# A change to a kernel

A Trainium2 kernel in Tile for eight cores. Each change is traced through the code before it is run; then its result is given, and at the end why.

## The inputs

From the reference program:

~~~python
kernel_name = 'mk_seq_postln_d2_jaxref_r8_9a316b'
~~~

The reference program's inputs, by name, type and shape, before any split over the cores:

~~~text
L0_attn_x: bfloat16 [16, 256, 128]
L0_attn_q_w: bfloat16 [16, 64, 128]
L0_attn_q_b: bfloat16 [16, 1, 64]
L0_attn_k_w: bfloat16 [16, 64, 128]
L0_attn_k_b: bfloat16 [16, 1, 64]
L0_attn_v_w: bfloat16 [16, 64, 128]
L0_attn_v_b: bfloat16 [16, 1, 64]
L0_attn_l_w: bfloat16 [128, 1024]
L0_attn_l_b: bfloat16 [1, 128]
L0_ffn_gate_w: bfloat16 [64, 128]
L0_ffn_gate_bias: bfloat16 [64]
L0_ffn_Wg: bfloat16 [64, 88, 128]
L0_ffn_Wu: bfloat16 [64, 88, 128]
L0_ffn_Wd: bfloat16 [64, 128, 88]
L0_ffn_Sg: bfloat16 [176, 128]
L0_ffn_Su: bfloat16 [176, 128]
L0_ffn_Sd: bfloat16 [128, 176]
L1_attn_wq: bfloat16 [128, 128]
L1_attn_bq: bfloat16 [128]
L1_attn_wk: bfloat16 [128, 128]
L1_attn_bk: bfloat16 [128]
L1_attn_wv: bfloat16 [128, 128]
L1_attn_bv: bfloat16 [128]
L1_attn_wo: bfloat16 [128, 128]
L1_attn_bo: bfloat16 [128]
L1_attn_rot_cos: bfloat16 [512, 4]
L1_attn_rot_sin: bfloat16 [512, 4]
L1_ffn_CB: bfloat16 [128, 128]
L1_ffn_SCB: bfloat16 [128]
L1_ffn_bias: bfloat16 [128]
~~~

## The kernel

This version passes the check below.

~~~python
import contextlib
import numpy as np
import ml_dtypes
import concourse.bass as bass
from concourse import mybir
BF = mybir.dt.bfloat16
F32 = mybir.dt.float32
AF = mybir.ActivationFunctionType
OP = mybir.AluOpType
AX = mybir.AxisListType
def input_shard_spec():
    return {"L0_attn_x": (("core_a", "core_b", "hbm"), None, None)}
def _consts():
    ident = np.eye(128, dtype=np.float32)
    sel = np.zeros((128, 4, 128), np.float32)
    for eg in range(4):
        for p in range(128):
            sel[eg * 16 + p // 8, eg, p] = 1.0
    p = np.arange(128)
    kmask = np.zeros((128, 64), np.float32)
    kmask[:] = (((p % 32) // 8)[:, None] == (np.arange(64) // 16)[None, :])
    vmask = np.zeros((128, 32), np.float32)
    vmask[:] = (((p % 64) // 16)[:, None] == (np.arange(32) // 8)[None, :])
    rep8 = (np.arange(128)[None, :] % 8 == p[:, None]).astype(np.float32)
    hsel = np.zeros((128, 4, 128), np.float32)
    for g in range(4):
        for h in range(4):
            hsel[g * 4 + h, g, (p % 64) // 16 == h] = 1.0
    cen = np.eye(128, dtype=np.float32) - 1.0 / 128.0
    return np.concatenate([ident, sel.reshape(128, 512), kmask, vmask, rep8, cen, hsel.reshape(128, 512)], axis=1)
def kernel(tc, ins, outs):
    nc = tc.nc
    out = outs[0]
    PE, DVE, ACT, POOL, SP = nc.tensor, nc.vector, nc.scalar, nc.gpsimd, nc.sync
    cst_d = nc.inline_tensor(_consts().astype(ml_dtypes.bfloat16), name="cst_bf")
    id32_d = nc.inline_tensor(np.eye(128, dtype=np.float32), name="cst_id32")
    with (
        tc.sbuf_pool(name="w", bufs=1) as W,
        tc.sbuf_pool(name="work", bufs=2) as S,
        tc.psum_pool(name="ps", bufs=4) as PS,
        tc.psum_pool(name="pm", bufs=2) as PM,
        tc.psum_pool(name="pacc", bufs=2) as PA,
        contextlib.ExitStack() as stack,
        tc.manual_schedule(),
    ):
        def wt(shape, name, d=BF):
            return W.tile(shape, d, name=name)
        def mm(name="mm", d=F32):
            return PM.tile([128, 2048 // (4 if d == F32 else 2)], d, name=name, tag="mm")
        def sb(name="s"):
            return PS.tile([128, 512], F32, name=name, tag="s")
        x_d = ins["L0_attn_x"]
        xT = wt([128, 512], "xT")
        wkT = wt([128, 1024], "wkT")
        wqT = wt([128, 1024], "wqT")
        wvT = wt([128, 1024], "wvT")
        kb = wt([128, 8], "kb")
        vb = wt([128, 1024], "vb")
        cst = wt([128, 128 + 512 + 64 + 32 + 128 + 128 + 512], "cst")
        ident = cst[:, 0:128]
        sel = cst[:, 128:640].rearrange("p (g q) -> p g q", g=4)
        kmask = cst[:, 640:704]
        vmask = cst[:, 704:736]
        rep8 = cst[:, 736:864]
        cen = cst[:, 864:992]
        hsel = cst[:16, 992:1504].rearrange("p (g q) -> p g q", g=4)
        id32 = wt([128, 128], "id32", F32)
        xtok = wt([128, 4, 128], "xtok")
        def hpd(k):
            return ins[k][:, :, :].rearrange("h p d -> (h p) d")
        def bload(eng, key, n, name, pool=None):
            t = (pool or wt)([128, n], name)
            eng.dma_start(out=t[:], in_=ins[key][:, :].flatten().partition_broadcast(128)
                          if len(ins[key].shape) == 2 else ins[key][:].partition_broadcast(128))
            return t
        wdn = [wt([128, 16, 88], f"wdn{g}") for g in range(4)]
        lwT = wt([128, 8, 128], "lwT")
        gwT = wt([128, 64], "gwT")
        sgT = wt([128, 176], "sgT")
        suT = wt([128, 176], "suT")
        wgT = [wt([128, 128, 11], f"wgT{g}") for g in range(4)]
        wuT = [wt([128, 128, 11], f"wuT{g}") for g in range(4)]
        sdn = wt([128, 176], "sdn")
        def load_wdn(g):
            SP.dma_start(out=wdn[g][:], in_=ins["L0_ffn_Wd"][g * 16:(g + 1) * 16].rearrange("e h i -> h e i"))
        POOL.dma_start(out=kb[:], in_=ins["L0_attn_k_b"][:, :, :].flatten().rearrange("(a q) -> q a", q=128))
        mhalf = wt([128, 2], "mhalf", F32)
        POOL.memset(mhalf[:], -0.5)
        SP.dma_start_transpose(xT[:], x_d[:, :, :].rearrange("b s d -> (b s) d"))
        SP.dma_start_transpose(wkT[:], hpd("L0_attn_k_w"))
        SP.dma_start_transpose(wqT[:], hpd("L0_attn_q_w"))
        SP.dma_start_transpose(wvT[:], hpd("L0_attn_v_w"))
        SP.dma_start(out=vb[:], in_=ins["L0_attn_v_b"][:, :, :].flatten().partition_broadcast(128))
        POOL.dma_start(
            out=xtok[:].rearrange("p (b i) d -> p b (i d)", b=2),
            in_=x_d[:, :, :].rearrange("b (p i) d -> p b (i d)", i=2))
        lb = bload(POOL, "L0_attn_l_b", 128, "lb")
        POOL.dma_start(out=id32[:], in_=id32_d[:, :])
        gb = bload(POOL, "L0_ffn_gate_bias", 64, "gb")
        SP.dma_start(out=cst[:], in_=cst_d[:, :])
        load_wdn(0)
        SP.dma_start_transpose(lwT[:], ins["L0_attn_l_w"][:, :])
        SP.dma_start_transpose(gwT[:], ins["L0_ffn_gate_w"][:, :])
        SP.dma_start_transpose(sgT[:], ins["L0_ffn_Sg"][:, :])
        SP.dma_start_transpose(suT[:], ins["L0_ffn_Su"][:, :])
        SP.dma_start(out=sdn[:], in_=ins["L0_ffn_Sd"][:, :])
        for g in range(4):
            SP.dma_start_transpose(wgT[g][:].rearrange("d p a -> d (p a)"),
                                   ins["L0_ffn_Wg"][g * 16:(g + 1) * 16].rearrange("e i d -> (e i) d"))
            SP.dma_start_transpose(wuT[g][:].rearrange("d p a -> d (p a)"),
                                   ins["L0_ffn_Wu"][g * 16:(g + 1) * 16].rearrange("e i d -> (e i) d"))
            if g < 3:
                load_wdn(g + 1)
        sq = {}
        for k in ("wk", "wq", "wv", "wo"):
            sq[k] = wt([128, 128], k + "T1")
            SP.dma_start_transpose(sq[k][:], ins["L1_attn_" + k][:, :])
        cbT0 = wt([128, 128], "cbT0")
        SP.dma_start_transpose(cbT0[:], ins["L1_ffn_CB"][:, :])
        xr = wt([128, 4, 128], "xr", F32)
        POOL.tensor_tensor(xr[:], xtok[:], lb[:].unsqueeze(1).to_broadcast([128, 4, 128]), op=OP.add)
        dmy = wt([128, 1], "dmy", F32)
        wdT = [wt([128, 11, 128], f"wdT{g}") for g in range(4)]
        sdT = wt([128, 2, 128], "sdT")
        def prep_wd(k):
            tp = mm("wdp", BF)
            if k == 6:
                for s in range(2):
                    PE.transpose(tp[:88, s * 128:(s + 1) * 128], sdn[:, s * 88:(s + 1) * 88], ident)
                DVE.tensor_copy(sdT[:88].rearrange("p s h -> p (s h)"), tp[:88, :256])
                return
            idx = list(range(k * 8, min(k * 8 + 8, 44)))
            for n, t in enumerate(idx):
                g, a = divmod(t, 11)
                PE.transpose(tp[:, n * 128:(n + 1) * 128],
                             wdn[g][:].rearrange("h e i -> h (e i)")[:, a:1408:11], ident)
            n0 = 0
            while n0 < len(idx):
                g, a = divmod(idx[n0], 11)
                n1 = n0
                while n1 < len(idx) and idx[n1] // 11 == g:
                    n1 += 1
                DVE.tensor_copy(wdT[g][:, a:a + n1 - n0, :],
                                tp[:, n0 * 128:n1 * 128].rearrange("p (a h) -> p a h", h=128))
                n0 = n1
        P1 = {}
        def load_l1():
            P1["bo"] = bload(SP, "L1_attn_bo", 128, "bo")
            P1["scb"] = bload(SP, "L1_ffn_SCB", 128, "scb")
            P1["fb"] = bload(SP, "L1_ffn_bias", 128, "fb")
            P1["bocol"] = wt([128, 1], "bocol")
            SP.dma_start(out=P1["bocol"][:], in_=ins["L1_attn_bo"][:].unsqueeze(1))
            P1["won"] = wt([128, 128], "won")
            SP.dma_start(out=P1["won"][:], in_=ins["L1_attn_wo"][:, :])
            bvr = P1["bvr"] = wt([128, 64], "bvr")
            r8 = P1["r8"] = wt([8, 34], "r8")
            SP.dma_start(out=r8[:, 0:16], in_=ins["L1_attn_bq"][:].rearrange("(c d) -> d c", d=8))
            SP.dma_start(out=r8[:, 16:32], in_=ins["L1_attn_bk"][:].rearrange("(c d) -> d c", d=8))
            for two in range(2):
                SP.dma_start(out=r8[two:8:2, 32:33], in_=ins["L1_attn_rot_cos"][256].unsqueeze(1))
                SP.dma_start(out=r8[two:8:2, 33:34], in_=ins["L1_attn_rot_sin"][256].unsqueeze(1))
            for half in range(2):
                SP.dma_start(
                    out=bvr[half * 64:(half + 1) * 64, :].rearrange("p (j d) -> p j d", d=8),
                    in_=ins["L1_attn_bv"][:].rearrange("(j c d) -> c j d", c=2, d=8)[half].partition_broadcast(64))
            csd = P1["csd"] = wt([128, 8], "csd")
            SP.dma_start(out=csd[:, 0:4], in_=ins["L1_attn_rot_cos"][256].partition_broadcast(128))
            SP.dma_start(out=csd[:, 4:8], in_=ins["L1_attn_rot_sin"][256].partition_broadcast(128))
        load_l1()
        wks = wt([128, 16, 4, 8], "wks")
        wqs = wt([128, 16, 4, 8], "wqs")
        MB = wt([128, 16, 64], "MB")
        cbT = wt([128, 128], "cbT")
        W2 = wt([128, 128], "W2")
        WO2 = wt([128, 128], "WO2")
        eps = wt([128, 1], "eps", F32)
        POOL.memset(eps[:], 1e-5)
        r8s = wt([128, 34], "r8s", F32)
        bqr = r8s[:, 0:16]
        def prep_l1():
            sq2 = wt([128, 8], "sq2", F32)
            csd = P1["csd"]
            POOL.tensor_tensor(sq2[:], csd[:], csd[:], op=OP.mult)
            c2 = wt([128, 4], "c2", F32)
            POOL.tensor_tensor(c2[:], sq2[:, 0:4], sq2[:, 4:8], op=OP.add)
            kscale = wt([128, 4], "kscale", F32)
            POOL.tensor_scalar(kscale[:], c2[:], float(1.0 / np.sqrt(8.0)), None, op0=OP.mult)
            wk_sc = wt([128, 128], "wk_sc")
            POOL.tensor_tensor(
                wk_sc[:].rearrange("m (c k two) -> m c k two", c=16, two=2),
                sq["wk"][:].rearrange("m (c k two) -> m c k two", c=16, two=2),
                kscale[:].unsqueeze(1).unsqueeze(3).to_broadcast([128, 16, 4, 2]), op=OP.mult)
            POOL.tensor_copy(wks[:], wk_sc[:].rearrange("m (c d) -> m c d", d=8).unsqueeze(2).to_broadcast([128, 16, 4, 8]))
            POOL.tensor_copy(wqs[:], sq["wq"][:].rearrange("m (c d) -> m c d", d=8).unsqueeze(2).to_broadcast([128, 16, 4, 8]))
            r8p = mm("r8p")
            PE.matmul(r8p[:, :34], rep8[:8], P1["r8"][:], start=True, stop=True)
            DVE.tensor_copy(r8s[:], r8p[:, :34])
            cq2 = wt([128, 2], "cq2", F32)
            POOL.tensor_tensor(cq2[:], r8s[:, 32:34], r8s[:, 32:34], op=OP.mult)
            krow = wt([128, 1], "krow", F32)
            POOL.tensor_tensor(krow[:], cq2[:, 0:1], cq2[:, 1:2], op=OP.add)
            bks = wt([128, 16], "bks", F32)
            POOL.tensor_scalar(bks[:], r8s[:, 16:32], krow[:], float(1.0 / np.sqrt(8.0)), op0=OP.mult, op1=OP.mult)
            POOL.tensor_tensor(MB[:], kmask.unsqueeze(1).to_broadcast([128, 16, 64]),
                               bks[:].unsqueeze(2).to_broadcast([128, 16, 64]), op=OP.mult)
            sc127 = wt([128, 128], "sc127", F32)
            POOL.tensor_scalar(sc127[:], P1["scb"][:], 1.0 / 127.0, None, op0=OP.mult)
            POOL.tensor_tensor(cbT[:], cbT0[:], sc127[:], op=OP.mult)
        def prep_w2():
            wp = mm("wp")
            PE.matmul(wp[:, :128], cen, cbT[:], start=True, stop=False)
            PE.matmul(wp[:, :128], cen, ident, start=False, stop=True)
            ACT.activation(W2[:], wp[:, :128], AF.Copy)
            wp2 = mm("wp2")
            PE.matmul(wp2[:, :128], P1["won"][:], W2[:], start=True, stop=True)
            ACT.activation(WO2[:], wp2[:, :128], AF.Copy)
        def layernorm(zp, res, y):
            z = S.tile([128, 2, 128], F32, name="z")
            DVE.tensor_tensor(z[:], zp, res, op=OP.add)
            st = S.tile([128, 2, 6], F32, name="st")
            mv = S.tile([128, 2, 2], F32, name="mv")
            for i in range(2):
                DVE.bn_stats(st[:, i, :], z[:, i, :])
            for i in range(2):
                DVE.bn_aggr(mv[:, i, :], st[:, i, :])
            ve = S.tile([128, 2], F32, name="ve")
            POOL.tensor_scalar(ve[:], mv[:, :, 1], 1e-5, None, op0=OP.add)
            rs = S.tile([128, 2], F32, name="rs")
            POOL.tensor_tensor(rs[:], ve[:], mhalf[:], op=OP.pow)
            for i in range(2):
                DVE.tensor_scalar(y[:, i, :], z[:, i, :], mv[:, i, 0:1], rs[:, i:i + 1],
                                  op0=OP.subtract, op1=OP.mult)
        every = wt([128, 2, 8, 256], "every")
        mine = wt([128, 2, 256], "mine")
        ccs = []
        col = contextlib.ExitStack()
        def enter_collective():
            ccs.append(col.enter_context(
                tc.collective(replica_groups=[list(range(8))], shared_outs=[every[:]], sems=2)))
        DEN_LO, DEN_HI = 1.0e-15, 1.0e25
        N_OK = 128 * 576
        ok = wt([128, 576], "ok")
        den0s = wt([128, 64], "den0s", F32)
        ones = wt([128, 1], "ones")
        POOL.memset(ones[:], 1.0)
        total = wt([1, 1], "total", F32)
        total_i = wt([1, 1], "total_i", mybir.dt.int32)
        def in_range(eng, flag, v, lo, hi):
            n = flag.shape[1]
            le = S.tile([128, n], BF, name=f"le{n}")
            eng.tensor_scalar(le[:], v, hi, None, op0=OP.is_le)
            if eng is DVE:
                DVE.scalar_tensor_tensor(flag, v, lo, le[:], op0=OP.is_ge, op1=OP.mult)
            else:
                ge = S.tile([128, n], BF, name=f"ge{n}")
                eng.tensor_scalar(ge[:], v, lo, None, op0=OP.is_ge)
                eng.tensor_tensor(flag, ge[:], le[:], op=OP.mult)
        def count_ok():
            cp = mm("count")
            PE.matmul(cp[:1, 0:256], ones[:], ok[:, 64:320], start=True, stop=False)
            PE.matmul(cp[:1, 0:256], ones[:], ok[:, 320:576], start=False, stop=False)
            PE.matmul(cp[:1, 0:64], ones[:], ok[:, 0:64], start=False, stop=True)
            junk = S.tile([1, 256], F32, name="junk")
            ACT.activation(junk[:], cp[:1, 0:256], AF.Copy, accum_out=total[:])
            POOL.tensor_copy(total_i[:], total[:])
        def forward(safe):
            def prep(f, *a):
                if not safe:
                    f(*a)
            l0 = contextlib.ExitStack()
            W0 = l0.enter_context(tc.sbuf_pool(name="l0", bufs=1))
            def w0(shape, name, d=BF):
                return W0.tile(shape, d, name=name)
            V = w0([128, 4, 1024], "V")
            qT = w0([128, 8, 512], "qT")
            kT = w0([128, 8, 512], "kT")
            den0 = wt([128, 2, 8, 2, 2], "den0", F32)
            rden0 = wt([128, 2, 8, 2, 2], "rden0", F32)
            ctxT = w0([128, 8, 512], "ctxT")
            x1 = wt([128, 4, 128], "x1", F32)
            x1T = wt([128, 512], "x1T")
            x1Tl = wt([128, 512], "x1Tl")
            def proj_qk(hp):
                kp = mm()
                PE.matmul(kp[:], wkT[:, hp * 128:(hp + 1) * 128], xT[:], start=True, stop=True)
                DVE.tensor_scalar(kT[:, hp, :], kp[:], kb[:, hp:hp + 1], None, op0=OP.add)
                qp = mm()
                PE.matmul(qp[:], wqT[:, hp * 128:(hp + 1) * 128], xT[:], start=True, stop=True)
                if hp < 2 or hp % 2:
                    ACT.activation(qT[:, hp, :], qp[:], AF.Copy)
                else:
                    DVE.tensor_copy(qT[:, hp, :], qp[:])
            def proj_v(tt, half):
                vp = mm()
                PE.matmul(vp[:], xT[:, tt * 128:(tt + 1) * 128], wvT[:, half * 512:(half + 1) * 512], start=True, stop=True)
                DVE.tensor_tensor(V[:, tt, half * 512:(half + 1) * 512], vp[:], vb[:, half * 512:(half + 1) * 512], op=OP.add)
            def scores(b, hp):
                E = W0.tile([128, 2, 2, 256], BF, name="E", bufs=6)
                sps = [sb("s0"), sb("s1")]
                for kt in range(2):
                    for hl in range(2):
                        r = slice(hl * 64, hl * 64 + 64)
                        c0 = b * 256 + kt * 128
                        PE.matmul(sps[hl][:, kt * 256:(kt + 1) * 256], kT[r, hp, c0:c0 + 128],
                                  qT[r, hp, b * 256:(b + 1) * 256], start=True, stop=True)
                if safe:
                    mx = W0.tile([128, 2, 2], F32, name="mx", bufs=2)
                    nmx = W0.tile([128, 2, 2], F32, name="nmx", bufs=2)
                    for hl in range(2):
                        DVE.tensor_reduce(mx[:, hl], sps[hl][:].rearrange("p (k q) -> p k q", k=2), axis=AX.X, op=OP.max)
                    DVE.tensor_scalar(nmx[:], mx[:], -0.125, None, op0=OP.mult)
                for hl in range(2):
                    for kt in range(2):
                        ACT.activation(E[:, hl, kt, :], sps[hl][:, kt * 256:(kt + 1) * 256], AF.Exp,
                                       bias=nmx[:, hl, kt:kt + 1] if safe else 0.0,
                                       scale=0.125, accum_out=den0[:, b, hp, kt, hl:hl + 1])
                return E
            cps = {}
            def scale_v(b, hp):
                DVE.reciprocal(rden0[:, b, hp], den0[:, b, hp])
                vs = W0.tile([128, 2, 2, 64], BF, name="vs", bufs=5)
                POOL.tensor_tensor(
                    vs[:], V[:, 2 * b:2 * b + 2, hp * 128:(hp + 1) * 128].rearrange("p k (h e) -> p k h e", h=2),
                    rden0[:, b, hp].unsqueeze(3).to_broadcast([128, 2, 2, 64]), op=OP.mult)
                return vs
            def ctx(b, hp, E, vs):
                if hp % 2 == 0:
                    cps[b] = PA.tile([128, 512], F32, name="cp", tag="acc")
                cp = cps[b]
                for kt in range(2):
                    for hl in range(2):
                        PE.matmul(cp[hl * 64:hl * 64 + 64, (hp % 2) * 256:(hp % 2) * 256 + 256], vs[:, kt, hl, :],
                                  E[:, hl, kt, :], start=(kt == 0), stop=(kt == 1))
                if hp % 2 == 1:
                    DVE.tensor_copy(ctxT[:, hp - 1:hp + 1, b * 256:(b + 1) * 256],
                                    cp[:].rearrange("p (h q) -> p h q", h=2))
            def oproj(b):
                yp = mm("yp")
                for i in range(2):
                    for hp in range(8):
                        PE.matmul(yp[:, i * 128:(i + 1) * 128], ctxT[:, hp, b * 256 + i:(b + 1) * 256:2], lwT[:, hp, :],
                                  start=(hp == 0), stop=(hp == 7))
                layernorm(yp[:, :256].rearrange("p (i d) -> p i d", i=2), xr[:, 2 * b:2 * b + 2, :], x1[:, 2 * b:2 * b + 2, :])
            def x1_t(b):
                tp = mm("tp")
                for i in range(2):
                    PE.transpose(tp[:, i * 128:(i + 1) * 128], x1[:, 2 * b + i, :], id32[:])
                cs = slice(b * 256, (b + 1) * 256)
                ACT.activation(x1T[:, cs], tp[:, :256], AF.Copy)
                DVE.tensor_tensor(x1Tl[:, cs], tp[:, :256], x1T[:, cs], op=OP.subtract)
            def half_tile(n, b):
                R, wg, wu, _ = weights(n)
                gu = sb("gu")
                cs = slice(b * 256, (b + 1) * 256)
                PE.matmul(gu[:R, 0:256], wg, x1T[:, cs], start=True, stop=True)
                PE.matmul(gu[:R, 256:512], wu, x1T[:, cs], start=True, stop=True)
                if b == 0:
                    live[n] = (S.tile([128, 512], BF, name="A0", bufs=HALF), S.tile([128, 512], BF, name="U0", bufs=HALF))
                A, U = live[n]
                ACT.activation(A[:R, cs], gu[:R, 0:256], AF.Silu)
                ACT.activation(U[:R, cs], gu[:R, 256:512], AF.Copy)
            tiles = [("s", s) for s in range(2)] + [(g, a) for g in range(4) for a in range(11)]
            NT, EARLY, HALF = len(tiles), 14, 8
            live = {}
            def weights(n):
                g, a = tiles[n]
                if g == "s":
                    return 88, sgT[:, a * 88:(a + 1) * 88], suT[:, a * 88:(a + 1) * 88], sdT[:88, a, :]
                return 128, wgT[g][:, :, a], wuT[g][:, :, a], wdT[g][:, a, :]
            steps = [(b, hp) for b in range(2) for hp in range(8)]
            extra = {0: [lambda: proj_v(0, 0), lambda: proj_v(1, 0)],
                     2: [lambda: proj_v(0, 1)], 3: [lambda: proj_v(1, 1)],
                     5: [lambda: proj_v(2, 0)], 6: [lambda: proj_v(3, 0)], 7: [lambda: prep(prep_wd, 0)],
                     8: [lambda: proj_v(2, 1), lambda: proj_v(3, 1)], 9: [lambda: prep(prep_wd, 1)], 10: [lambda: prep(prep_wd, 2)],
                     11: [lambda: prep(prep_wd, 3), lambda: prep(prep_wd, 6)],
                     12: [lambda: oproj(0)], 13: [lambda: prep(prep_wd, 4)], 14: [lambda: x1_t(0), lambda: prep(prep_wd, 5)]}
            proj_qk(0)
            proj_qk(1)
            pend, pend2 = [], []
            for n, (b, hp) in enumerate(steps):
                pend.append((b, hp, scores(b, hp)))
                if b == 0 and hp + 2 < 8:
                    proj_qk(hp + 2)
                if len(pend) > 1:
                    pb, ph, E = pend.pop(0)
                    pend2.append((pb, ph, E, scale_v(pb, ph)))
                for f in extra.get(n, []):
                    f()
                if len(pend2) > 2:
                    ctx(*pend2.pop(0))
            pb, ph, E = pend.pop(0)
            pend2.append((pb, ph, E, scale_v(pb, ph)))
            half_tile(0, 0)
            half_tile(1, 0)
            ctx(*pend2.pop(0))
            half_tile(2, 0)
            ctx(*pend2.pop(0))
            half_tile(3, 0)
            ctx(*pend2.pop(0))
            half_tile(4, 0)
            oproj(1)
            for n in range(5, HALF):
                half_tile(n, 0)
            x1_t(1)
            prep(prep_l1)
            DVE.tensor_copy(den0s[:], den0[:].rearrange("p b h k l -> p (b h k l)"))
            lg = mm("lg")
            for tt in range(4):
                cs = slice(tt * 128, (tt + 1) * 128)
                PE.matmul(lg[:, tt * 64:(tt + 1) * 64], x1T[:, cs], gwT[:], start=True, stop=False)
                PE.matmul(lg[:, tt * 64:(tt + 1) * 64], x1Tl[:, cs], gwT[:], start=False, stop=True)
            th = wt([128, 256], "th", F32)
            ACT.activation(th[:], lg[:, :256], AF.Tanh, scale=0.5)
            sc = wt([128, 4, 64], "sc", F32)
            DVE.tensor_scalar(sc[:].rearrange("p a e -> p (a e)"), th[:], 0.5, 0.5, op0=OP.mult, op1=OP.add)
            scc = wt([128, 4, 64], "scc", F32)
            DVE.tensor_tensor(scc[:], sc[:], gb[:].unsqueeze(1).to_broadcast([128, 4, 64]), op=OP.add)
            g3 = scc[:].rearrange("p a (g e) -> p (a g) e", e=8)
            hi = wt([128, 32, 4], "hi", F32)
            lo = wt([128, 32, 4], "lo", F32)
            DVE.tensor_tensor(hi[:], g3[:, :, 0:4], g3[:, :, 4:8], op=OP.max)
            DVE.tensor_tensor(lo[:], g3[:, :, 0:4], g3[:, :, 4:8], op=OP.min)
            for n in (2, 1):
                nh = wt([128, 32, n], f"hi{n}", F32)
                nl = wt([128, 32, n], f"lo{n}", F32)
                na = wt([128, 32, n], f"la{n}", F32)
                DVE.tensor_tensor(na[:], hi[:, :, 0:n], hi[:, :, n:2 * n], op=OP.min)
                DVE.tensor_tensor(nl[:], lo[:, :, 0:n], lo[:, :, n:2 * n], op=OP.max)
                DVE.tensor_tensor(nl[:], nl[:], na[:], op=OP.max)
                DVE.tensor_tensor(nh[:], hi[:, :, 0:n], hi[:, :, n:2 * n], op=OP.max)
                hi, lo = nh, nl
            NEG, POS = -1.0e30, 1.0e30
            gsx = wt([128, 4, 12], "gsx", F32)
            POOL.memset(gsx[:], NEG)
            DVE.tensor_tensor(gsx[:, :, 0:8], hi[:].rearrange("p (a g) o -> p a (g o)", a=4),
                              lo[:].rearrange("p (a g) o -> p a (g o)", a=4), op=OP.add)
            g8 = wt([128, 4, 8], "g8", F32)
            grep = wt([128, 4, 12], "grep", F32)
            for tt in range(4):
                DVE.max(g8[:, tt, :], gsx[:, tt, 0:8])
            DVE.memset(g8[:, :, 4:8], NEG)
            for tt in range(4):
                DVE.match_replace(grep[:, tt, :], g8[:, tt, :], gsx[:, tt, :], POS)
            gm = wt([128, 4, 8], "gm", F32)
            DVE.tensor_scalar(gm[:], grep[:, :, 0:8], 1.0e29, None, op0=OP.is_ge)
            msk = wt([128, 4, 64], "msk", F32)
            DVE.tensor_tensor(msk[:].rearrange("p a (g e) -> p (a g) e", e=8), g3,
                              gm[:].rearrange("p a g -> p (a g)").unsqueeze(2).to_broadcast([128, 32, 8]), op=OP.mult)
            e8 = wt([128, 4, 8], "e8", F32)
            rep = wt([128, 4, 64], "rep", F32)
            sw = wt([128, 4, 64], "sw", F32)
            swn = wt([128, 4], "swn", F32)
            for tt in range(4):
                DVE.max(e8[:, tt, :], msk[:, tt, :])
            for tt in range(4):
                DVE.match_replace(rep[:, tt, :], e8[:, tt, :], msk[:, tt, :], POS)
            for tt in range(4):
                DVE.scalar_tensor_tensor(sw[:, tt, :], rep[:, tt, :], 1.0e29, sc[:, tt, :], op0=OP.is_ge, op1=OP.mult,
                                         accum_out=swn[:, tt:tt + 1])
            swe = wt([128, 4], "swe", F32)
            DVE.tensor_scalar(swe[:], swn[:], 1e-20, None, op0=OP.add)
            swr = wt([128, 4], "swr", F32)
            DVE.reciprocal(swr[:], swe[:])
            rw = wt([128, 4, 64], "rw")
            for tt in range(4):
                DVE.tensor_scalar(rw[:, tt, :], sw[:, tt, :], swr[:, tt:tt + 1], 2.5, op0=OP.mult, op1=OP.mult)
            def rw_t():
                rwp = mm("rwp", BF)
                for tt in range(4):
                    PE.transpose(rwp[:64, tt * 128:(tt + 1) * 128], rw[:, tt, :], ident)
                DVE.tensor_copy(rwT[:], rwp[:64, :512])
            def rw_bcast(g):
                bp = mm("bp")
                PE.matmul(bp[:], sel[:64, g, :], rwT[:], start=True, stop=True)
                if g % 2:
                    ACT.activation(rwb[g][:], bp[:], AF.Copy)
                else:
                    DVE.tensor_copy(rwb[g][:], bp[:])
            rwT = wt([64, 512], "rwT")
            rwb = [wt([128, 512], f"rwb{g}") for g in range(4)]
            l0.close()
            moe = contextlib.ExitStack()
            M = moe.enter_context(tc.sbuf_pool(name="moe", bufs=1))
            acc = PA.tile([128, 512], F32, name="acc", tag="acc")
            def up_gate(n, by_act):
                R, wg, wu, _ = weights(n)
                pool = mm if n % 3 == 2 and n >= EARLY else sb
                gp, up = pool("gp"), pool("up")
                PE.matmul(gp[:R], wg, x1T[:], start=True, stop=True)
                PE.matmul(up[:R], wu, x1T[:], start=True, stop=True)
                A = M.tile([128, 512], BF, name="A", bufs=EARLY - HALF + 7)
                ACT.activation(A[:R], gp[:R], AF.Silu)
                if by_act:
                    U = M.tile([128, 512], BF, name="U", bufs=EARLY - HALF + 6)
                    ACT.activation(U[:R], up[:R], AF.Copy)
                    up = U
                live[n] = (A, up)
            def gate1(n, eng):
                R = weights(n)[0]
                A, U = live[n]
                g = tiles[n][0]
                if g == "s":
                    H = M.tile([128, 512], BF, name="H", bufs=10)
                    DVE.tensor_tensor(H[:R], U[:R], A[:R], op=OP.mult)
                    live[n] = (H, None)
                    return
                B = M.tile([128, 512], BF, name="B", bufs=8)
                if eng is POOL:
                    POOL.tensor_tensor(B[:], U[:], rwb[g][:], op=OP.mult)
                    live[n] = (B, A[:])
                else:
                    DVE.tensor_tensor(B[:], U[:], A[:], op=OP.mult)
                    live[n] = (B, rwb[g][:])
            def gate2(n):
                B, other = live[n]
                if other is not None:
                    H = M.tile([128, 512], BF, name="H", bufs=10)
                    DVE.tensor_tensor(H[:], B[:], other, op=OP.mult)
                    live[n] = (H, None)
                ready.append(n)
            order, ready = [], []
            def down(n):
                R, _, _, wd = weights(n)
                H, _ = live.pop(n)
                for tt in range(4):
                    PE.matmul(acc[:, tt * 128:(tt + 1) * 128], H[:R, tt * 128:(tt + 1) * 128], wd,
                              start=(len(order) == 0 and tt == 0), stop=(len(order) == NT - 1 and tt == 3))
                order.append(n)
            for n in range(HALF):
                half_tile(n, 1)
            for n in range(HALF, EARLY - 1):
                up_gate(n, True)
            rw_t()
            rw_bcast(0)
            up_gate(EARLY - 1, True)
            for g in range(1, 4):
                rw_bcast(g)
            gate1(0, DVE)
            gate1(1, DVE)
            back = list(range(2, EARLY))
            ready += [0, 1]
            fast, slow, prev = [], [], None
            for n in range(EARLY, NT + 1):
                if n < NT:
                    up_gate(n, n % 2 == 0)
                    if n % 2 == 0:
                        gate1(n, POOL)
                while len(ready) > 2:
                    down(ready.pop(0))
                if prev is not None and prev % 2:
                    gate1(prev, DVE)
                if back and n % 5 in (0, 2):
                    m = back.pop(0)
                    if n % 5:
                        gate1(m, DVE)
                        fast.append(m)
                    else:
                        gate1(m, POOL)
                        slow.append((n + 2, m))
                if fast:
                    gate2(fast.pop(0))
                if prev is not None:
                    if prev % 2:
                        fast.append(prev)
                    else:
                        slow.append((n + 1, prev))
                while slow and slow[0][0] <= n:
                    gate2(slow.pop(0)[1])
                prev = n
                if n == EARLY + 10:
                    prep(prep_w2)
                if n == EARLY + 14 and not safe:
                    in_range(POOL, ok[:, 0:64], den0s[:], DEN_LO, DEN_HI)
            rest = fast + [m for _, m in slow]
            for m in back:
                gate1(m, DVE)
                if rest:
                    gate2(rest.pop(0))
                rest.append(m)
                while len(ready) > 2:
                    down(ready.pop(0))
            for m in rest:
                gate2(m)
            for m in ready:
                down(m)
            ACT.preload_act_table_set("natural_log_exp_and_others")
            moe.close()
            l1 = contextlib.ExitStack()
            W1 = l1.enter_context(tc.sbuf_pool(name="l1", bufs=1))
            def w1(shape, name, d=BF):
                return W1.tile(shape, d, name=name)
            if not safe:
                enter_collective()
            x2 = w1([128, 4, 128], "x2")
            x2r = w1([128, 4, 128], "x2r", F32)
            x2T = w1([128, 2, 256], "x2T")
            Kb = w1([128, 2, 16, 64], "Kb")
            Qm = w1([128, 2, 16, 4, 16], "Qm")
            Qa = w1([128, 2, 16, 2, 16], "Qa")
            Qs = w1([128, 2, 16, 16], "Qs")
            Qf = w1([128, 2, 2, 16, 8], "Qf")
            Vn = w1([128, 8, 64], "Vn")
            Vb = w1([128, 8, 8, 32], "Vb")
            x2bT = w1([128, 2, 256], "x2bT")
            Qr = w1([128, 2, 8, 64], "Qr")
            wv_e = sq["wv"][:].rearrange("m (j c d) -> m c j d", c=2, d=8)
            kmb = kmask.unsqueeze(1).to_broadcast([128, 8, 64])
            bo, fb, bvr = P1["bo"], P1["fb"], P1["bvr"]
            def stats(z, on_act=True):
                st = S.tile([128, 2, 6], F32, name="st")
                mv = S.tile([128, 2, 2], F32, name="mv")
                for i in range(2):
                    DVE.bn_stats(st[:, i, :], z[:, i, :])
                for i in range(2):
                    DVE.bn_aggr(mv[:, i, :], st[:, i, :])
                lv = S.tile([128, 2], F32, name="lv")
                rs = S.tile([128, 2], F32, name="rs")
                if on_act:
                    ACT.activation(lv[:], mv[:, :, 1], AF.Ln, bias=eps[:])
                    ACT.activation(rs[:], lv[:], AF.Exp, scale=-0.5)
                else:
                    POOL.tensor_scalar(lv[:], mv[:, :, 1], 1e-5, None, op0=OP.add)
                    POOL.tensor_tensor(rs[:], lv[:], mhalf[:], op=OP.pow)
                return mv, rs
            def normed(y, z, mv, rs):
                for i in range(2):
                    DVE.tensor_scalar(y[:, i, :], z[:, i, :], mv[:, i, 0:1], rs[:, i:i + 1],
                                      op0=OP.subtract, op1=OP.mult)
            def ln2_z(b):
                z = S.tile([128, 2, 128], F32, name="z")
                DVE.tensor_tensor(z[:], acc[:, b * 256:(b + 1) * 256].rearrange("p (i d) -> p i d", i=2),
                                  x1[:, 2 * b:2 * b + 2, :], op=OP.add)
                return z
            def x2_transpose(b):
                tp = mm("tp2", BF)
                for i in range(2):
                    PE.transpose(tp[:, i * 128:(i + 1) * 128], x2[:, 2 * b + i, :], ident)
                src = tp[:, :256].rearrange("d (i p) -> d i p", i=2)
                dst = x2T[:, b, :].rearrange("d (p i) -> d i p", i=2)
                DVE.tensor_copy(dst, src)
            def l1_res(b):
                bs = slice(2 * b, 2 * b + 2)
                POOL.tensor_tensor(x2bT[:, b], x2T[:, b], P1["bocol"][:].to_broadcast([128, 256]), op=OP.add)
                POOL.tensor_tensor(x2r[:, bs, :], x2[:, bs, :], bo[:].unsqueeze(1).to_broadcast([128, 2, 128]), op=OP.add)
            def l1_proj(b, wsrc, half, pool):
                kp = pool("kp")
                for c8 in range(8):
                    c = half * 8 + c8
                    for g in range(4):
                        PE.matmul(kp[g * 32:(g + 1) * 32, c8 * 64:(c8 + 1) * 64],
                                  wsrc[:, c].rearrange("m h d -> m (h d)"),
                                  x2T[:, b, g * 64:(g + 1) * 64], start=True, stop=True)
                return kp[:].rearrange("r (c t) -> r c t", c=8)
            def l1_k(b, half):
                cs = slice(half * 8, half * 8 + 8)
                DVE.tensor_tensor(Kb[:, b, cs], l1_proj(b, wks, half, mm), kmb, op=OP.mult)
                DVE.tensor_tensor(Kb[:, b, cs], Kb[:, b, cs], MB[:, cs], op=OP.add)
            def l1_q(b, half, pool=None):
                kp = l1_proj(b, wqs, half, pool or mm)
                if b == 0:
                    ACT.activation(Qr[:, half], kp, AF.Copy)
                    kp = Qr[:, half]
                return lambda: DVE.tensor_tensor(
                    Qm[:, b, half * 8:half * 8 + 8].rearrange("r c h t -> r c (h t)"), kp, kmb, op=OP.mult)
            def l1_qfin(b):
                DVE.tensor_tensor(Qa[:, b].rearrange("r c h t -> r c (h t)"),
                                  Qm[:, b, :, 0:2].rearrange("r c h t -> r c (h t)"),
                                  Qm[:, b, :, 2:4].rearrange("r c h t -> r c (h t)"), op=OP.add)
                DVE.tensor_tensor(Qs[:, b], Qa[:, b, :, 0], Qa[:, b, :, 1], op=OP.add)
                DVE.tensor_tensor(Qf[:, b].rearrange("r i t c -> r c i t"),
                                  Qs[:, b].rearrange("r (c i) t -> r c i t", i=2),
                                  bqr.rearrange("r (c i) -> r c i", i=2).unsqueeze(3).to_broadcast([128, 8, 2, 16]),
                                  op=OP.add)
            def l1_v(b):
                vp = mm("vp1")
                for g in range(4):
                    for c2i in range(2):
                        PE.matmul(vp[c2i * 64:(c2i + 1) * 64, g * 64:(g + 1) * 64],
                                  x2T[:, b, g * 64:(g + 1) * 64], wv_e[:, c2i], start=True, stop=True)
                DVE.tensor_tensor(Vn[:, b * 4:b * 4 + 4], vp[:, :256].rearrange("p (a f) -> p a f", a=4),
                                  bvr[:].unsqueeze(1).to_broadcast([128, 4, 64]), op=OP.add)
                for a in range(b * 4, b * 4 + 4):
                    POOL.tensor_tensor(Vb[:, a].rearrange("p j (h d) -> p j h d", d=8),
                                       Vn[:, a].rearrange("p (j d) -> p j d", d=8).unsqueeze(2).to_broadcast([128, 8, 4, 8]),
                                       vmask.rearrange("p (h d) -> p h d", d=8).unsqueeze(1).to_broadcast([128, 8, 4, 8]),
                                       op=OP.mult)
            nmT = w1([16, 2, 256], "nmT")
            def l1_max(b):
                mh = S.tile([128, 2, 2, 4, 4], F32, name="mh")
                for g in range(4):
                    r = slice(g * 32, (g + 1) * 32)
                    for i in range(2):
                        for half in range(2):
                            sp = sb("smax")
                            PE.matmul(sp[:], Qf[r, b, i].rearrange("r t c -> r (t c)"),
                                      Kb[r, b, half * 8:half * 8 + 8].rearrange("r c t -> r (c t)"),
                                      start=True, stop=True, tile_position=(g * 32, 0))
                            DVE.tensor_reduce(mh[:, half, i, g], sp[:].rearrange("q (c h t) -> q h c t", c=8, h=4),
                                              axis=AX.XY, op=OP.max)
                mm_ = S.tile([128, 2, 16], F32, name="mm_")
                DVE.tensor_tensor(mm_[:], mh[:, 0].rearrange("q i g h -> q i (g h)"),
                                  mh[:, 1].rearrange("q i g h -> q i (g h)"), op=OP.max)
                nm = S.tile([128, 2, 16], BF, name="nm")
                DVE.tensor_scalar(nm[:], mm_[:], -1.0, None, op0=OP.mult)
                tp = mm("tpm", BF)
                for i in range(2):
                    PE.transpose(tp[:16, i * 128:(i + 1) * 128], nm[:, i, :], ident)
                DVE.tensor_copy(nmT[:, b], tp[:16, :256])
            def l1_scores(b, jp):
                if safe and jp == 0:
                    l1_k(b, 1)
                    l1_max(b)
                E1 = W1.tile([128, 4, 512], BF, name="E1", bufs=3)
                sps = [sb(f"l1s{g}") for g in range(4)]
                for g in range(4):
                    for j2 in range(2):
                        j = jp * 2 + j2
                        r = slice(g * 32, (g + 1) * 32)
                        PE.matmul(sps[g][:, j2 * 256:(j2 + 1) * 256],
                                  Kb[r, b, 2 * j:2 * j + 2, :].rearrange("r c t -> r (c t)"),
                                  Qf[r, b].rearrange("r i t c -> r (i t c)"), start=True, stop=not safe,
                                  tile_position=(g * 32, 0))
                        if safe:
                            PE.matmul(sps[g][:, j2 * 256:(j2 + 1) * 256], hsel[:, g, :], nmT[:, b], start=False, stop=True)
                for g in range(4):
                    ACT.activation(E1[:, g, :], sps[g][:], AF.Exp)
                return E1
            nds = {}
            def l1_pv(b, jp, E1):
                if jp == 0:
                    nds[b] = PA.tile([128, 512], F32, name="nd", tag="acc")
                nd = nds[b]
                for j2 in range(2):
                    j = jp * 2 + j2
                    for wi in range(2):
                        for g in range(4):
                            r = slice(g * 32, (g + 1) * 32)
                            PE.matmul(nd[r, wi * 256:(wi + 1) * 256],
                                      Vb[:, b * 4 + g, j, :] if wi == 0 else vmask,
                                      E1[:, g, j2 * 256:(j2 + 1) * 256],
                                      start=(j == 0 and wi == 0), stop=(j == 7 and wi == 1),
                                      tile_position=(0, g * 32))
            def l1_o(b):
                nd = nds[b]
                rd = S.tile([128, 256], F32, name="rd")
                if b == 0:
                    DVE.reciprocal(rd[:], nd[:, 256:512])
                    if not safe:
                        in_range(DVE, ok[:, 64:320], nd[:, 256:512], DEN_LO, DEN_HI)
                else:
                    ld = S.tile([128, 256], F32, name="ld")
                    ACT.activation(ld[:], nd[:, 256:512], AF.Ln)
                    ACT.activation(rd[:], ld[:], AF.Exp, scale=-1.0)
                    if not safe:
                        in_range(POOL, ok[:, 320:576], ld[:], float(np.log(DEN_LO)), float(np.log(DEN_HI)))
                oT = S.tile([128, 256], BF, name="oT")
                DVE.tensor_tensor(oT[:], nd[:, 0:256], rd[:], op=OP.mult)
                return oT
            def l1_out(b, oT):
                bs = slice(2 * b, 2 * b + 2)
                yp = mm("yp1")
                fp = mm("fp")
                for i in range(2):
                    PE.matmul(yp[:, i * 128:(i + 1) * 128], oT[:, i * 128:(i + 1) * 128], sq["wo"][:], start=True, stop=True)
                for i in range(2):
                    PE.matmul(fp[:, i * 128:(i + 1) * 128], x2bT[:, b, i:256:2], W2[:], start=(i == 0), stop=False)
                for i in range(2):
                    PE.matmul(fp[:, i * 128:(i + 1) * 128], oT[:, i * 128:(i + 1) * 128], WO2[:], start=False, stop=(i == 1))
                z = S.tile([128, 2, 128], F32, name="z")
                DVE.tensor_tensor(z[:], yp[:, :256].rearrange("p (i d) -> p i d", i=2), x2r[:, bs, :], op=OP.add)
                _, rs = stats(z, b == 1)
                if b == 1 and not safe:
                    count_ok()
                z4 = S.tile([128, 2, 128], F32, name="z4")
                for i in range(2):
                    DVE.scalar_tensor_tensor(z4[:, i, :], fp[:, i * 128:(i + 1) * 128], rs[:, i:i + 1], fb[:],
                                             op0=OP.mult, op1=OP.add)
                mv, rs = stats(z4, b == 1)
                normed(mine[:, b].rearrange("p (i d) -> p i d", i=2), z4, mv, rs)
            z0 = ln2_z(0)
            s0 = stats(z0)
            z1 = ln2_z(1)
            normed(x2[:, 0:2, :], z0, *s0)
            x2_transpose(0)
            s1 = stats(z1)
            l1_k(0, 0)
            q0 = l1_q(0, 0, sb)
            q1 = l1_q(0, 1, sb)
            q0()
            q1()
            l1_qfin(0)
            l1_v(0)
            E = {(0, 0): l1_scores(0, 0)}
            normed(x2[:, 2:4, :], z1, *s1)
            x2_transpose(1)
            if not safe:
                l1_k(0, 1)
            l1_res(0)
            def piece1():
                l1_v(1)
                l1_k(1, 0)
            def piece3():
                l1_q(1, 1)()
                l1_qfin(1)
            def piece4():
                if not safe:
                    l1_k(1, 1)
                l1_res(1)
            def piece6():
                l1_out(0, oTs.pop(0))
            pieces = {0: piece1, 1: lambda: l1_q(1, 0)(), 2: piece3, 3: piece4, 5: piece6}
            oTs = []
            seq = [(b, jp) for b in range(2) for jp in range(4)]
            for n, s_ in enumerate(seq):
                if n < 7:
                    E[seq[n + 1]] = l1_scores(*seq[n + 1])
                if n in pieces:
                    pieces[n]()
                l1_pv(*s_, E.pop(s_))
                if n == 3:
                    oTs.append(l1_o(0))
            l1_out(1, l1_o(1))
            l1.close()
        forward(False)
        n_ok = nc.values_load(total_i[0:1, 0:1], min_val=0, max_val=N_OK)
        with tc.If(n_ok < N_OK, preferred_fallthrough_block=False):
            forward(True)
        cc = ccs[0]
        for b in range(2):
            cc.remote_dma_broadcast_einops(every[:, b], mine[:, b], remote_sem=cc.sems[b], repeat="R p f -> S p R f")
        for b in range(2):
            cc.wait_inc(cc.sems[b], 16, acquire=[every[:, b]])
        col.close()
        for b in range(2):
            SP.dma_start(
                out=out[:, :, :].rearrange("(r b) (p i) d -> b p r (i d)", b=2, i=2)[b], in_=every[:, b])
~~~

## The check

Each version is built for the chip and then run in the instruction-level simulator with its race detector on. The run must end, and the outputs must be finite and agree with the reference within bounds. A version can fail by a data race, a semaphore race, a deadlock, NaN or inf, wrong values, a read of memory that it has not written, or a refusal by the build. The simulator fills memory that was never written with NaN and refuses most reads of bytes that still belong to an earlier tile. Tile gives a tile its slot at its first write; tiles of one tag take their slots in the order in which the code first writes them, while other ready work may be reordered; a deadlock over slots is found when the kernel is built.

## Change 1, to the kernel above

~~~diff
--- before.py
+++ after.py
@@ -823,7 +823,7 @@
             l1.close()
         forward(False)
         n_ok = nc.values_load(total_i[0:1, 0:1], min_val=0, max_val=N_OK)
-        with tc.If(n_ok < N_OK, preferred_fallthrough_block=False):
+        with tc.If(n_ok < N_OK + 1, preferred_fallthrough_block=False):
             forward(True)
         cc = ccs[0]
         for b in range(2):
~~~

### Trace

1. One hunk. `tc.If(n_ok < N_OK, ...)` becomes `tc.If(n_ok < N_OK + 1, ...)`. With `N_OK = 128 * 576` = 73728, the immediate goes to 73729. No tile, bank, semaphore, tag or shape is altered; only when `forward(True)` runs.

2. When is the branch taken? `total_i` counts flags of 0 or 1 in `ok`. `count_ok` sums 64 + 256 + 256 columns over 128 partitions, so it is at most 73728, as `max_val=N_OK` declares. `n_ok < 73729` holds for every value, so the guarded pass always runs after the fast one. Does the builder fold or reject a comparison its bounds decide? No printed line settles that.

3. Are the operands of the second pass still there? `forward(True)` skips `prep`, so it needs `wdT`, `sdT`, `wks`, `wqs`, `MB`, `r8s`, `W2`, `WO2`. All are `W` tiles made once outside `forward` and written in the first pass. `xT`, the weights, `xr`, `kb` and `vb` are never overwritten. `enter_collective` sits under `if not safe`, so `every` is opened once.

4. Tiles named again, such as `x1`, `den0`, `rwb0`, have bufs=1 in `W`; their second first write waits for readers of the first. Pools `l0`, `moe` and `l1` close and reopen. This text was already built with the branch inside, so slots do not change.

5. Layer 0 safe lines. For (b, hp), `mx[:, hl]` gets two maxima over 256 columns of `sps[hl]`; hl = 0, 1 fill all four. `nmx` is -0.125 times that, and Exp uses scale 0.125 with bias `nmx[:, hl, kt:kt + 1]`, a [128,1] pointer. Every exponent is at most about 0 and one is 0, so `den0` is about 1 or more. The reciprocal scales V by the same key, so the shift cancels. Steps 0, 8 and 15 behave alike.

6. Layer 1: is `Kb` complete before `l1_max`? At `l1_scores(0, 0)`, `l1_k(0, 0)` and `l1_qfin(0)` precede, and `l1_k(0, 1)` runs inside. `l1_scores(1, 0)` is called at n = 3; `l1_k(1, 0)` ran at n = 0 in `piece1` and `l1_qfin(1)` at n = 2 in `piece3`; half 1 is again made inside. The later calls are skipped by `if not safe`. Nothing is read unwritten.

7. `l1_max` shapes: stationary 32 x 128, moving 32 x 512, out 512 fp32, one bank. The reduce splits 512 as c=8, h=4, t=16 and leaves 4 values in `mh[:, half, i, g]`; the 16 (half, i, g) triples fill it. `nm` is [128, 2, 16], transposed into `tp[:16]`, copied to `nmT[:, b]`, 16 x 256. Each `smax` takes one of four `s` slots, freed by its reduce, and no `l1s` tile is held yet in that call.

8. The shift: `hsel[g*4+h, g, p]` is 1 where `(p % 64)//16 == h`. Score rows are (c, t) with 64 t per c, so h matches; columns (i, t, c) match the transposed `nm`. The matmul has K=16, M=128, N=256 onto the region just started with `stop=not safe`, so it adds. The following `start=True` for j2 = 1 clears the bank's bits but not data, after the j2 = 0 group has ended.

9. Is the pair a bank conflict? For g = 1, 2, 3 the score matmul uses `tile_position=(g * 32, 0)`, while the `hsel` operands start at partition 0, hence another row tile, and both write `sps[g]`. The Trainium skill's PSUM page says writes of different row tiles to one bank × quadrant can collide, and software must keep them apart; the tensor engine page says matmuls start and complete in program order, though overlapping. No semaphore lies between them. Whether the unseen `hsel` tile spans 32 rows or the whole array, no printed line says, so this stays possible rather than certain.

10. Values: the negative maximum is rounded to bf16, but the same shift enters numerator and denominator and cancels. `nd` denominators stay far from zero, so `reciprocal` and Ln are finite. `mine` is rewritten in full for b = 0 and 1, then broadcast after the If.

11. Weighing: the change forces a mathematically equivalent recomputation whose inputs survive. The riskiest access is the `hsel` matmul into `sps[g]`, closed for values by in-order accumulation with `start=False`, and open only for a row-tile conflict. A pass is the likelier forecast, a bank conflict next.

Verdict before the run: it passes the check (chance of passing: 69 in 100).

### Result

The version failed with a data race.

~~~text
concourse.bass_interp.WorkerRaceCondition: Worker process crashed during simulation: 1 (exit code 1), 2 (exit code 1), 3 (exit code 1), 4 (exit code 1), 5 (exit code 1), 6 (exit code 1), 7 (exit code 1), 8 (exit code 1)
Worker 1 raised bass_rust.PsumBankConflict: PSUM bank conflict (core 0): PE WRITE(l1s1_4013) and the earlier PE WRITE(l1s1_4013) both use PSUM bank 1, partitions 0-31, and nothing orders them: the earlier instruction is PE instruction #3364 and engine PE is only synchronized with PE instructions through #3354. PSUM collision: two Tensor Engine matmuls from different row tiles (stationary operands at SBUF partitions 32 and 0, tiling mode 32x128) write the same PSUM bank quadrant (partitions 0-127 and 0-127) without ordering. The PE array runs different row tiles of one tiling mode concurrently; [cut]
Prior Instruction I-4020 :  PE Matmult out=[dt.float32@l1s1_4013_set:[[512, 128], [1, 256]]] in=[dt.bfloat16@Qf_3761_set+16384:[[512, 32], [1, 256]], dt.bfloat16@Kb_3757_set+65536:[[2048, 32], [1, 128]]] start_tensor_calc=True stop_tensor_calc=False tile_size=(32, 128) tile_position=(32, 0) ldweights=False  layer=timed_kernel
Current Instruction I-4021 :  PE Matmult out=[dt.float32@l1s1_4013_set:[[512, 128], [1, 256]]] in=[dt.bfloat16@nmT_3766_set:[[512, 16], [1, 256]], dt.bfloat16@cst_117_set+1120:[[1504, 16], [1, 128]]] start_tensor_calc=False stop_tensor_calc=True tile_size=(32, 128) tile_position=(0, 0) ldweights=False  layer=timed_kernel
Prior Instruction Traceback:
File "kernel.py", line 827, in kernel
forward(True)
File "kernel.py", line 793, in forward
E = {(0, 0): l1_scores(0, 0)}
File "kernel.py", line 719, in l1_scores
PE.matmul(sps[g][:, j2 * 256:(j2 + 1) * 256],
Fi
~~~

## Trying a fix

Step 9 named this pair: prior I-4020 has `tile_position=(32, 0)`, current I-4021 reads `nmT` and `cst` at `(0, 0)`, both with `tile_size=(32, 128)`, both writing `l1s1_4013`, bank 1. The forced pass exposes it. The shift's operands must share the score matmul's row tile for every g.

~~~diff
--- before.py
+++ after.py
@@ -26,5 +26,5 @@
     for g in range(4):
         for h in range(4):
-            hsel[g * 4 + h, g, (p % 64) // 16 == h] = 1.0
+            hsel[g * 32 + g * 4 + h, g, (p % 64) // 16 == h] = 1.0
     cen = np.eye(128, dtype=np.float32) - 1.0 / 128.0
     return np.concatenate([ident, sel.reshape(128, 512), kmask, vmask, rep8, cen, hsel.reshape(128, 512)], axis=1)
@@ -64,5 +64,5 @@
         rep8 = cst[:, 736:864]
         cen = cst[:, 864:992]
-        hsel = cst[:16, 992:1504].rearrange("p (g q) -> p g q", g=4)
+        hsel = cst[:, 992:1504].rearrange("p (g q) -> p g q", g=4)
         id32 = wt([128, 128], "id32", F32)
         xtok = wt([128, 4, 128], "xtok")
@@ -685,5 +685,5 @@
                                        vmask.rearrange("p (h d) -> p h d", d=8).unsqueeze(1).to_broadcast([128, 8, 4, 8]),
                                        op=OP.mult)
-            nmT = w1([16, 2, 256], "nmT")
+            nmT = w1([128, 2, 256], "nmT")
             def l1_max(b):
                 mh = S.tile([128, 2, 2, 4, 4], F32, name="mh")
@@ -701,10 +701,11 @@
                 DVE.tensor_tensor(mm_[:], mh[:, 0].rearrange("q i g h -> q i (g h)"),
                                   mh[:, 1].rearrange("q i g h -> q i (g h)"), op=OP.max)
-                nm = S.tile([128, 2, 16], BF, name="nm")
-                DVE.tensor_scalar(nm[:], mm_[:], -1.0, None, op0=OP.mult)
+                nm = S.tile([128, 2, 128], BF, name="nm")
+                DVE.tensor_scalar(nm[:].rearrange("q i (k c) -> q i k c", c=16),
+                                  mm_[:].unsqueeze(2).to_broadcast([128, 2, 8, 16]), -1.0, None, op0=OP.mult)
                 tp = mm("tpm", BF)
                 for i in range(2):
-                    PE.transpose(tp[:16, i * 128:(i + 1) * 128], nm[:, i, :], ident)
-                DVE.tensor_copy(nmT[:, b], tp[:16, :256])
+                    PE.transpose(tp[:, i * 128:(i + 1) * 128], nm[:, i, :], ident)
+                DVE.tensor_copy(nmT[:, b], tp[:, :256])
             def l1_scores(b, jp):
                 if safe and jp == 0:
@@ -722,5 +723,6 @@
                                   tile_position=(g * 32, 0))
                         if safe:
-                            PE.matmul(sps[g][:, j2 * 256:(j2 + 1) * 256], hsel[:, g, :], nmT[:, b], start=False, stop=True)
+                            PE.matmul(sps[g][:, j2 * 256:(j2 + 1) * 256], hsel[r, g, :], nmT[r, b], start=False, stop=True,
+                                      tile_position=(g * 32, 0))
                 for g in range(4):
                     ACT.activation(E1[:, g, :], sps[g][:], AF.Exp)
~~~

Eight copies of the 16 negative maxima fill all 128 transposed rows. The selector row `g * 32 + g * 4 + h` picks the same maximum as before, and its 32-row matmul shares the score's row tile. All contracted rows are written and finite. `nm` grows from 64 to 512 bytes in two slots, which should fit. The remaining risk is a later fault in the forced pass, hidden until now by the stop at I-4021. Chance of passing: 82 in 100.

The patched version passed the check.

The run confirms that the forced pass now completes with agreeing values; the patched version was not run on a chip. The patch cures the fault: score and shift use the same row tile for every g, and the recomputation stays forced. It costs some on-chip space for `nm`. The printed code shows no other accumulating pair with differing row tiles.

## Why change 1 failed

The rule is on the Trainium skill's PSUM page: different row tiles may not write one bank × quadrant at the same time, and software must keep them apart. Tile gives two PE instructions queue order only, which does not do that. Nothing protected these lines before the change either. The pass of the first version implies that `n_ok` reached `N_OK` on the check's inputs, so `forward(True)` did not run. The conflict already lay in the guarded branch, and inputs that lead into it would have met it.

A chip is harmed as well: the PSUM page measured error 1004 for such pairs at four or more fp32 columns; here there are 256.

The trace in hindsight. Step 9 found the very pair, then left it "possible rather than certain" because no printed line gave the tile span. The code already told against a pass: `hsel = cst[:16, ...]` and an `nmT` of 16 partitions make K = 16, which fits one 32-row tile starting at partition 0, while the score operands have 32 rows at `g * 32`.

Step 11 then closed values by "in-order accumulation with `start=False`", although starting and completing in program order does not stop two streams from overlapping. Step 8 also treated the accumulation as settled.

Steps 5, 6 and 7 hold, and the patched version, which still forces the second pass, agrees with the reference. The trace named no second fault, and the run showed none.

To carry over. When a change makes a formerly skipped branch run, check each two matmuls there that write one PSUM bank × quadrant, whether they accumulate or not. Take their row tiles from the operands' start partitions and row counts. Where the row tiles differ and the tiling mode is the same, something beyond PE queue order must keep the two writes apart.
